# A change to a kernel

A Trainium2 kernel in raw Bass. Each change is traced through the code before it is run; then its result is given, and at the end why.

## The inputs

From the reference program:

~~~python
kernel_name = 'mk_vit_tower_d1_tok_img256_2c0ea5'
~~~

The reference program's inputs, by name, type and shape:

~~~text
x: float32 [4, 64, 512, 64]
L0_tok_W: float32 [256, 1152]
L0_attn_W_qkv: float32 [256, 768]
L0_attn_b_qkv: float32 [768]
L0_attn_W_out: float32 [256, 256]
L0_attn_b_out: float32 [256]
L0_ffn_router_w: float32 [8, 256]
L0_ffn_w1: float32 [8, 256, 256]
L0_ffn_b1: float32 [8, 256]
L0_ffn_w2: float32 [8, 256, 256]
L0_ffn_b2: float32 [8, 256]
~~~

## The kernel

This version passes the check below. Parts that the changes do not touch are left out, as marked.

~~~python
from contextlib import ExitStack
import concourse.bass as bass
from concourse import mybir
F32 = mybir.dt.float32
F32R = mybir.dt.float32r
F16 = mybir.dt.float16
I32 = mybir.dt.int32
U32 = mybir.dt.uint32
ALU = mybir.AluOpType
ACT = mybir.ActivationFunctionType
AX = mybir.AxisListType
ds = bass.ds
P = 128
B, C, T, V = 4, 64, 512, 64
D = 256
E = 8
PATCH, STRIDE = 16, 8
NPATCH = T // STRIDE
NT = V * NPATCH
TILES = NT // P
ALL = B * TILES
CHUNK_TILES = 4
CHUNKS = TILES // CHUNK_TILES
CT = CHUNK_TILES * P
KC = C * PATCH // P
ROWS = CT // V * STRIDE // 2 + STRIDE // 2
XC = ROWS * V
XQ = XC // 4
DC = D // P
FREQ = [(0, f) for f in range(PATCH // 2 + 1)] + [(1, f) for f in range(1, PATCH // 2)]
KW = len(FREQ) * C // P
WS = 64.0
KS = 256.0
EPS_LN, EPS_DIV, EPS_NORM = 1e-5, 1e-7, 1e-12
BLOCK = 256
NBLOCKS = 2 * (B * NT // BLOCK + E - 1)
LIST_BLOCKS = B * NT // BLOCK
CAP = B * NT + BLOCK
LISTS = 2 * E
XR = 2 * D + 8
RING = 12
TR = 6
LEAD = TILES + 8
HA = 8
STEPS = ALL + LEAD + 13
SETS = [(0, NBLOCKS // 2), (NBLOCKS // 2, NBLOCKS // 2)]
LATE_COUNT = STEPS - 4
YR = 6
SETUP_LOADS = 16
UC = 3
assert sum(n for _, n in SETS) == NBLOCKS and (SETS[0][1] - E + 1) * BLOCK >= B * NT and YR == 2 * UC
assert LATE_COUNT == ALL + LEAD + 9
def build(nc, a, out):
    ctx = ExitStack()
    with ctx:
        def sb(name, shape, dt, of=ctx):
            return of.enter_context(nc.sbuf_tensor(name, shape, dt))
        def sem(name):
            return ctx.enter_context(nc.semaphore(name))
        xs_rows = [nc.dram_tensor(f"xs_rows{x}", (E * CAP, XR // 2), F32, kind="Internal").ap() for x in range(2)]
        h_rows = nc.dram_tensor("h_rows", (B * NT, D), F32, kind="Internal").ap()
# ... lines 62 to 113 left out
        before = sb("before", [P, LISTS], F16)
# ... lines 115 to 123 left out
        gate = sb("gate", [P, YR, 2], F32)
# ... lines 125 to 182 left out
        xT = [xT_all[:, n] for n in range(UC)]
# ... lines 184 to 187 left out
        def tail(rows, x, dt=F32):
            return rows[:, :, 2 * D:XR].bitcast(dt)[:, :, x]
        def turned(x, d, t, n=1):
            at = t % LEAD * P
            return xnT[:, x, d, at:at + n * P]
        bank = [ctx.enter_context(nc.psum_tensor(f"bank{n}", [P, 512], F32)) for n in range(8)]
        def half(n, s):
            return bank[n][:, D * s:D * s + D]
        logits_at = bank[4][:, 0:4 * E]
# ... lines 197 to 217 left out
        kx_kept, kx_turned, kxT_kept = sem("kx_kept"), sem("kx_turned"), sem("kxT_kept")
        norms_made, norms_rooted, m_summed, m_ready = (
            sem("norms_made"), sem("norms_rooted"), sem("m_summed"), sem("m_ready"))
        p2_made, p1_made, q_rooted = sem("p2_made"), sem("p1_made"), sem("q_rooted")
        p2_used, p1_used, r_q_made = sem("p2_used"), sem("p1_used"), sem("r_q_made")
        var2_made, sd2_made, rstd2_made = sem("var2_made"), sem("sd2_made"), sem("rstd2_made")
# ... lines 224 to 227 left out
        sel_made, ranks_made, slots_made, before_made = (
            sem("sel_made"), sem("ranks_made"), sem("slots_made"), sem("before_made"))
        ranks_read = sem("ranks_read")
        stage_in = [sem(f"stage_in{n}") for n in range(3)]
        w_hi_made, w_lo_made = sem("w_hi_made"), sem("w_lo_made")
        counts_made, blocks_made = sem("counts_made"), sem("blocks_made")
        spare_in, pads_made, pads_stored = sem("spare_in"), sem("pads_made"), sem("pads_stored")
        xg_in = [sem(f"xg_in{n}") for n in range(UC)]
        xg_turned, xT_made = sem("xg_turned"), sem("xT_made")
        up_made, gelu_made, g_split = sem("up_made"), sem("gelu_made"), sem("g_split")
        down_made, y_made = sem("down_made"), sem("y_made")
        rows_summed, base_made = sem("rows_summed"), sem("base_made")
        y_stored = [sem(f"y_stored{n}") for n in range(UC)]
        tanh_made, gates_made = sem("tanh_made"), sem("gates_made")
        def all_meet(eng, k):
            settled(eng)
            eng.drain().then_inc(phase_end, 1)
            eng.wait_ge(phase_end, 5 * k)
            settled(eng)
        def settled(eng):
            eng.sem_inc(waited, 1)
        def three(eng, o, hi, lo, w_hi, w_lo, first, last, free=False):
            eng.matmul(o, hi, w_hi, start=first, stop=False, skip_group_check=free)
            eng.matmul(o, lo, w_hi, start=False, stop=False, skip_group_check=free)
            return eng.matmul(o, hi, w_lo, start=False, stop=last, skip_group_check=free)
        def before_last(i):
            return 32 * ((i - UC) // UC)
        SLOTS = range(NBLOCKS + 3)
        def second(n):
            return n >= SETS[1][0]
        def pieces_at(s):
            return [j for j in (2 * s, 2 * s + 1) if 0 <= j < 10]
        def chain_at(s):
            b, k = divmod(s - TILES, TILES)
            return (b, k) if s >= TILES and b < B else (None, None)
        ALONE = LEAD - 4
        def turn_at(t):
            return half(7 if t < ALONE else 1, 0)
        LAST = (B - 1) * TILES
        def p2_at(u):
            return half(2 if u >= LAST and u % 2 else 6, 0)
        def p1_at(u):
            return half(3 if u >= LAST and u % 2 else 7, 0)
        def p_free(u):
            return u - 1 if u >= LAST + 2 else u
        def row_tile(t):
            return slice(t * P, t * P + P)
        block = ctx.enter_context(nc.Block())
        @block.sync
        def _(sp):
            def load(o, i):
                sp.dma_start(o, i).then_inc(loaded, 16)
            for t, name in ((ident[:], "ident"), (x_raw[:, 0, 0:P], "tri"), (x_raw[:, 0, 128:256], "coef"),
                            (x_raw[:, 0, 256:320], "pair")):
                sp.dma_start(t, a["c_" + name]).then_inc(coef_loaded, 16)
            sp.dma_start(scr[:, 0:2048].rearrange("p (q d) -> p q d", q=KW), a["w_tok"]).then_inc(w_tok_loaded, 16)
            for name, t in (("pick", pick), ("iota_e", iota_e), ("region0", region0),
                            ("thr", thr), ("upto", upto), ("iota_b", iota_b), ("ids_0", ids_0),
# ... lines 286 to 299 left out
            def load_x(c, q):
                sp.wait_ge(x_hi_done, 4 * (c - 1) + q + 1)
                sp.wait_ge(x_lo_done, 4 * (c - 1) + q + 1)
                sp.dma_start(x_raw[:, q, :], a["x"][c][:, q * XQ:(q + 1) * XQ]).then_inc(x_in[q], 16)
            def spill(t):
                sp.wait_ge(h_kept, t + 1)
                sp.dma_start(h_rows[row_tile(t), :], h_a[:, t % HA, :]).then_inc(h_spilled[t % HA], 16)
            def load_h(t):
                sp.wait_ge(h_spilled[t % HA], 16 * (t // HA) + 16)
                if t >= RING:
                    sp.wait_ge(xn2_made, t - RING + 1)
                sp.dma_start(h_b[:, t % RING, :], h_rows[row_tile(t), :]).then_inc(h_in[t % RING], 16)
# ... lines 312 to 328 left out
            def tiles_landed(ring, each, first, last):
                for t in range(first, last):
                    sp.wait_ge(ring[t % RING], each * (t // RING + 1))
            def store_pads(slot):
                sp.wait_ge(pads_made, 1)
                for l in range(slot * E, slot * E + E):
                    at = sp.value_load(pad_u[0:1, l:l + 1], min_val=0, max_val=E * CAP - BLOCK)
                    sp.dma_start(xs_rows[slot][ds(at, BLOCK), :].rearrange("(h p) d -> p h d", p=P), nothing).then_inc(pads_stored, 16)
                sp.dma_start(xs_rows[slot][E * CAP - BLOCK:E * CAP, :]
                             .rearrange("(h p) d -> p h d", p=P), nothing).then_inc(pads_stored, 16)
            def load_block(n):
# ... lines 340 to 347 left out
                if n >= UC:
                    sp.wait_ge(xg_turned, n - UC + 1)
                    sp.wait_ge(gates_made, n - UC + 1)
                    sp.wait_ge(base_made, min(n - UC + 1, SETS[1][0]))
                settled(sp)
                at = sp.value_load(row_u[0:1, n:n + 1], min_val=0, max_val=E * CAP - BLOCK)
                sp.dma_start(xg32[n % UC].rearrange("p (h d) -> p h d", h=2),
                             xs_rows[int(second(n))][ds(at, BLOCK), :].rearrange("(h p) d -> p h d", p=P)).then_inc(xg_in[n % UC], 16)
            def slot(n):
                if n == 0:
                    load_block(0)
                    load_block(1)
                if n + 2 < NBLOCKS:
                    load_block(n + 2)
                if n == 0:
                    store_pads(1)
# ... lines 364 to 378 left out
            for n in range(UC):
                sp.wait_ge(y_stored[n], 32 * len(range(n, NBLOCKS, UC)))
        @block.tensor
        def _(pe):
# ... lines 383 to 406 left out
            def turn(t):
                pe.wait_ge(xn_made, t + 1)
                if 1 <= t < ALONE:
                    pe.wait_ge(xnT_hi_made, t)
                    pe.wait_ge(xnT_lo_made, t)
                if t >= ALONE:
                    pe.wait_ge(k2_made, t)
                for d in range(DC):
                    mm = pe.transpose(turn_at(t)[:, d * P:d * P + P], xn32[:, t % 2, d * P:d * P + P], ident[:, :])
                mm.then_inc(xn_turned, 1)
            def keys(t):
                pe.wait_ge(xnT_hi_made, t + 1)
                pe.wait_ge(xnT_lo_made, t + 1)
                if t >= 1:
                    pe.wait_ge(k2_made, t)
                o = half(1, 1)
                for d in range(DC):
                    three(pe, o, turned(0, d, t), turned(1, d, t), w_k[:, 0, d, :], w_k[:, 1, d, :], d == 0, False)
                pe.matmul(o, first2[:, :], row_k[:, :], start=False, stop=True).then_inc(k_made, 1)
            def add_kx(t):
                pe.wait_ge(k2_hi_made, t + 1)
                pe.wait_ge(k2_lo_made, t + 1)
                if t % TILES == 0 and t > 0:
                    pe.wait_ge(kx_kept, t // TILES)
                for c in range(DC):
                    hi, lo = [k[:, t % 2, c * P:c * P + P] for k in (k2_hi, k2_lo)]
                    mm = three(pe, bank[2 + c][:, 0:D + 1], hi, lo, xn_hi[:, t % 4, 0:D + 1], xn_lo[:, t % 4, 0:D + 1],
                               t % TILES == 0, t % TILES == TILES - 1, free=True)
                mm.then_inc(kx_added, 1)
            def queries(G):
                if G >= 1:
                    pe.wait_ge(q_rooted, G)
                if G >= 4:
                    pe.wait_ge(ranks_read, G - 3)
                for f in range(DC):
                    for d in range(DC):
                        w_hi, w_lo = [w_q[:, x, d, f * P:f * P + P] for x in range(2)]
                        mm = three(pe, bank[4 + f][:, :], w_hi, w_lo, turned(0, d, 4 * G, 4), turned(1, d, 4 * G, 4),
                                   d == 0, d == 1)
                mm.then_inc(q_made, 1)
            def sum_norms(G):
                pe.wait_ge(q4_split, G + 1)
                pe.wait_ge(q2_made, G + 1)
                if G % CHUNKS == 0:
                    pe.wait_ge(norms_rooted, G // CHUNKS + 1)
                for t in range(4):
                    o = s4_at[:, 2 * t:2 * t + 2]
                    pe.matmul(o, q4_hi[:, t * P:t * P + P], ones_r[:, :], start=True, stop=False)
                    mm = pe.matmul(o, q4_lo[:, t * P:t * P + P], ones_r[:, :], start=False, stop=True)
                mm.then_inc(s4_made, 1)
            def product_2(u):
                b = u // TILES
                if u % TILES == 0:
                    pe.wait_ge(m_ready, b + 1)
                pe.wait_ge(q2_split, u + 1)
                if u >= 1:
                    pe.wait_ge(p2_used, p_free(u))
                for c in range(DC):
                    mm = three(pe, p2_at(u), q2_hi[:, u % 2, c, :], q2_lo[:, u % 2, c, :], m_at[:, b % 2, 0, c, :],
                               m_at[:, b % 2, 1, c, :], c == 0, c == 1)
                mm.then_inc(p2_made, 1)
            def product_1(u):
                if u == 0:
                    pe.wait_ge(xnT_hi_made, ALONE)
                    pe.wait_ge(xnT_lo_made, ALONE)
                if u >= 1:
                    pe.wait_ge(p1_used, p_free(u))
                if u == LAST:
                    pe.wait_ge(kx_kept, B)
                o = p1_at(u)
                for d in range(DC):
                    three(pe, o, turned(0, d, u), turned(1, d, u), w_vo[:, 0, d, :], w_vo[:, 1, d, :], d == 0, False)
                pe.matmul(o, first2[:, :], row_o[:, :], start=False, stop=True).then_inc(p1_made, 1)
# ... lines 480 to 513 left out
            def route(G):
                pe.wait_ge(xn2T_made, 4 * G + 4)
                if G + 3 < ALL // 4:
                    pe.wait_ge(q2_made, G + 4)
                if G >= 1:
                    pe.wait_ge(ranks_read, G)
                for t in range(4 * G, 4 * G + 4):
                    o = logits_at[:, E * (t % 4):E * (t % 4) + E]
                    for d in range(DC):
                        hi, lo = [xn2T[:, t % TR, (2 * x + d) * P:(2 * x + d) * P + P] for x in range(2)]
                        mm = three(pe, o, hi, lo, w_r[:, 0, d, :], w_r[:, 1, d, :], d == 0, d == 1)
                mm.then_inc(logits_made, 1)
            def ranks(G):
                pe.wait_ge(sel_made, G + 1)
                if G >= 1:
                    pe.wait_ge(before_made, G)
                lists = hot[:].rearrange("p t s e -> p t (s e)")
                pe.matmul(ranks_at, earlier[:, :], lists, start=True, stop=False)
                for t in range(3):
                    pe.matmul(ranks_at[:, t + 1:4, :], ones16[:, :], lists[:, t, :].unsqueeze(1).to_broadcast([P, 3 - t, LISTS]),
                              start=False, stop=False)
                pe.matmul(ranks_at, ones16[:, :], before[:, :].unsqueeze(1).to_broadcast([P, 4, LISTS]), start=False, stop=True)\
                  .then_inc(ranks_made, 1)
            def turn_kx(b):
# ... lines 538 to 541 left out
                for c in range(DC):
                    for d in range(DC):
                        mm = pe.transpose(bank[0][:, d * D + c * P:d * D + c * P + P], kxs[:, c, d * P:d * P + P], ident[:, :])
                mm.then_inc(kx_turned, 1)
                pe.wait_ge(k4_added, (b + 1) * TILES)
# ... lines 547 to 551 left out
            def sum_m(b):
                pe.wait_ge(kxT_kept, b + 1)
                pe.wait_ge(h_kept, min(b * TILES + TILES + 8, ALL))
                if b >= 1:
                    pe.wait_ge(xn2T_made, (b + 1) * TILES - LEAD + 2)
                for c in range(DC):
                    for d in range(DC):
                        mm = pe.matmul(half(0, c), kxT[:, d * D + c * P:d * D + c * P + P], w_vo32[:, d, :],
                                       start=d == 0, stop=d == 1)
                mm.then_inc(m_summed, 1)
            def count(o, chunks):
                pe.wait_ge(before_made, chunks)
                pe.matmul(o[:, 0:LISTS], ones16[:, :], before[:, :], start=True, stop=True).then_inc(counts_made, 1)
            def turn_block(n):
                if n == 0:
                    pe.wait_ge(m_ready, B)
                if n >= 1:
                    pe.wait_ge(xT_made, n)
                pe.wait_ge(xg_in[n % UC], 16 * (n // UC) + 16)
                o = bank[0][:, :].bitcast(F16)
                for hh in range(2):
                    for x in range(4):
                        mm = pe.transpose(o[:, x * BLOCK + hh * P:x * BLOCK + hh * P + P],
                                          xg[n % UC][:, hh, x * P:x * P + P], ident16[:, :])
                mm.then_inc(xg_turned, 1)
            def expert(n):
                return pe.value_load(blk_e[0:1, n:n + 1], min_val=0, max_val=E - 1)
            def up(n, e):
                if n == 0:
                    pe.wait_ge(w_lo_made, 10)
                    pe.wait_ge(xn2T_made, ALL)
                    pe.wait_ge(p2_used, ALL)
                    pe.wait_ge(p1_used, ALL)
                pe.wait_ge(xT_made, n + 1)
                if n >= 2:
                    pe.wait_ge(gelu_made, n - 1)
                for f in range(DC):
                    for d in range(DC):
                        w_hi, w_lo = [w_1[:, x, ds(e, 1), d, f * P:f * P + P].rearrange("p o n -> p (o n)")
                                      for x in range(2)]
                        mm = three(pe, half(1 + n % 2, f), w_hi, w_lo, xT[n % UC][:, d, :], xT[n % UC][:, 2 + d, :],
                                   d == 0, d == 1)
                mm.then_inc(up_made, 1)
            def down(n, e):
                pe.wait_ge(g_split, n + 1)
                if n >= 1:
                    pe.wait_ge(y_made, n)
                for hh in range(2):
                    o = half(3, hh)
                    for f in range(DC):
                        hi, lo = [x[n % UC][:, f * BLOCK + hh * P:f * BLOCK + hh * P + P] for x in (g_hi, g_lo)]
                        w_hi, w_lo = [w_2[:, x, ds(e, 1), f, :].rearrange("p o n -> p (o n)") for x in range(2)]
                        three(pe, o, hi, lo, w_hi, w_lo, f == 0, False)
                    mm = pe.matmul(o, first2[:, :], row_2[:, ds(e, 1), :].rearrange("p o n -> p (o n)"),
                                   start=False, stop=True)
                mm.then_inc(down_made, 1)
            expert_of = {}
            def slot(n):
                if n < NBLOCKS:
                    turn_block(n)
                if 0 <= n - 1 < NBLOCKS:
                    expert_of[n - 1] = expert(n - 1)
                    up(n - 1, expert_of[n - 1])
                if 0 <= n - 2 < NBLOCKS:
                    down(n - 2, expert_of[n - 2])
            for s in range(STEPS):
# ... lines 618 to 655 left out
        def _(act):
            def w_tok_high(j):
                act.wait_ge(w_made, j + 1)
                for k in (2 * j, 2 * j + 1):
                    ins = act.activation(w_tok[:, 0, k, :], half(j, k % 2), ACT.Copy)
                ins.then_inc(w_kept, 1)
            w_tok_high(0)
            w_tok_high(1)
            for q in range(4):
                act.wait_ge(x_in[q], 16)
                act.activation(x_hi[:, 0, q * XQ:(q + 1) * XQ], x_raw[:, q, :], ACT.Copy).then_inc(x_hi_done, 1)
            w_tok_high(2)
            w_tok_high(3)
            act.wait_ge(w_made, KC // 2 + 2)
            act.activation(w_vo32[:], bank[4][:, :].rearrange("p (c n) -> p c n", c=DC), ACT.Copy)
            act.activation(bvo[:], half(5, 0), ACT.Copy).then_inc(w_kept, 1)
            all_meet(act, 1)
            def normalise(t):
                act.wait_ge(rstd_made, t // 4 + 1)
                if t >= 2:
                    act.wait_ge(xn_turned, t - 1)
                    act.wait_ge(xn_lo_made, t - 1)
                if t >= 4:
                    act.wait_ge(kx_added, t - 3)
                settled(act)
                act.activation(xn32[:, t % 2, :], h_a[:, t % HA, :], ACT.Identity, scale=rstd[:, t % 4:t % 4 + 1],
                               bias=norm_by[:, t % 4:t % 4 + 1]).then_inc(xn_made, 1)
                act.wait_ge(xn_made, t + 1)
                act.activation(xn_hi[:, t % 4, 0:D], xn32[:, t % 2, :], ACT.Copy).then_inc(xn_hi_made, 1)
            def keys_high(t):
                act.wait_ge(k_scaled, t + 1)
                if t >= 2:
                    act.wait_ge(kx_added, t - 1)
                act.activation(k2_hi[:, t % 2, :], k2[:, t % 2, :], ACT.Copy, scale=k_scale[:, t % 2:t % 2 + 1])\
                   .then_inc(k2_hi_made, 1)
            def fourth_keys(t):
                if t >= 2:
                    act.wait_ge(k4_added, t - 1)
                act.activation(k4[:, t % 2, :], k2[:, t % 2, :], ACT.Square, scale=k_scale[:, t % 2:t % 2 + 1])\
                   .then_inc(k4_made, 1)
            def x_high(c, q):
                act.wait_ge(x_in[q], 16 * c + 16)
                if c >= 2:
                    act.wait_ge(h_made, 4 * (c - 1))
                act.activation(x_hi[:, c % 2, q * XQ:(q + 1) * XQ], x_raw[:, q, :], ACT.Copy).then_inc(x_hi_done, 1)
            def keep_h(g):
                act.wait_ge(h_made, g + 1)
                if g >= LEAD + 6:
                    act.wait_ge(xn2_turned, g - LEAD - 5)
                if g >= HA:
                    act.wait_ge(h_spilled[g % HA], 16 * (g // HA))
                act.activation(h_a[:, g % HA, :], half(0, 0), ACT.Copy).then_inc(h_kept, 1)
            def xnT_high(t):
                act.wait_ge(xn_turned, t + 1)
                if t >= LEAD:
                    act.wait_ge(p1_made, t - LEAD + 1)
                at = t % LEAD * P
                act.activation(xnT[:, 0, :, at:at + P], turn_at(t).rearrange("p (c t) -> p c t", c=DC), ACT.Copy)\
                   .then_inc(xnT_hi_made, 1)
            def square_keys(t):
                act.wait_ge(k_made, t + 1)
                if t >= 2:
                    act.wait_ge(k2_lo_made, t - 1)
                act.activation(k2[:, t % 2, :], half(1, 1), ACT.Square, scale=1.0 / WS, accum_out=k2s[:, t % 2:t % 2 + 1])\
                   .then_inc(k2_made, 1)
            def squares(G):
                act.wait_ge(q_made, G + 1)
                if G >= 2:
                    act.wait_ge(q2_split, 4 * (G - 1))
                for f in range(DC):
                    ins = act.activation(q2[:, G % 2, f, :], bank[4 + f][:, :], ACT.Square, scale=1.0 / WS,
                                         bias=col_q[:, f:f + 1])
                ins.then_inc(q2_made, 1)
            def fourth_powers(G):
                act.wait_ge(q2_made, G + 1)
                if G >= 1:
                    act.wait_ge(q4_summed, G)
                if G % CHUNKS == 1:
                    act.wait_ge(m_ready, G // CHUNKS + 1)
                act.activation(q4[:].rearrange("p c t -> p (c t)"), q2[:, G % 2].rearrange("p c t -> p (c t)"), ACT.Square)\
                   .then_inc(q4_made, 1)
            def q4_high(G):
                act.wait_ge(q4_summed, G + 1)
                if G >= 1:
                    act.wait_ge(s4_made, G)
                act.activation(q4_hi[:], q4s[:], ACT.Copy).then_inc(q4_hi_made, 1)
            def q2_high(u):
                act.wait_ge(q2_made, u // 4 + 1)
                if u >= 2:
                    act.wait_ge(p2_made, u - 1)
                at = u % 4 * P
                act.activation(q2_hi[:, u % 2], q2[:, u // 4 % 2, :, at:at + P], ACT.Copy).then_inc(q2_hi_made, 1)
            def root_norms(G):
                act.wait_ge(s4_made, G + 1)
                if G >= 1:
                    act.wait_ge(r_q_made, G)
                act.activation(q_n[:, :], s4_at[:, 0:8:2], ACT.Sqrt).then_inc(q_rooted, 1)
            def normalise_2(t):
                s = t % 4
                act.wait_ge(rstd2_made, t // 4 + 1)
                if t >= 2:
                    act.wait_ge(xn2_lo_made, t - 1)
                settled(act)
                act.activation(xn2_32[:, t % 2, :], h_b[:, t % RING, :], ACT.Identity, scale=rstd2[:, s:s + 1],
                               bias=norm_by2[:, s:s + 1]).then_inc(xn2_made, 1)
            def finish_rows(t):
                act.wait_ge(xn2_made, t + 1)
                if t >= RING:
                    act.wait_ge(rows_stored[t % RING], 32 * (t // RING))
                act.activation(xrow[:, t % RING, 0:D], xn2_32[:, t % 2, :], ACT.Copy).then_inc(xn2_hi_made, 1)
            def keep_turned(t):
                act.wait_ge(xn2_turned, t + 1)
                if t >= TR:
                    act.wait_ge(logits_made, (t - TR) // 4 + 1)
                act.activation(xn2T[:, t % TR, :], half(0, 1).bitcast(F16), ACT.Copy).then_inc(xn2T_made, 1)
            def weights_high(j):
                act.wait_ge(stage_in[j % 3], 16 * (j // 3) + 16)
                w, e = (w_1, w_2)[j % 2], (j - 2) // 2 * 2
                act.activation(w[:, 0, e:e + 2].rearrange("p e c d -> p (e c d)"), stage[j % 3], ACT.Copy, scale=WS)\
                   .then_inc(w_hi_made, 1)
            def gelu(n):
                e = act.value_load(blk_e[0:1, n:n + 1], min_val=0, max_val=E - 1)
                act.wait_ge(up_made, n + 1)
                if n >= UC:
                    act.wait_ge(g_split, n - UC + 1)
                for f in range(DC):
                    ins = act.activation(g32[n % UC][:, f * BLOCK:f * BLOCK + BLOCK], half(1 + n % 2, f), ACT.Gelu,
                                         scale=1.0 / WS, bias=col_1[:, ds(e, 1), f:f + 1].rearrange("p o n -> p (o n)"))
                ins.then_inc(gelu_made, 1)
            def tanh(n):
                act.wait_ge(xg_in[n % UC], 16 * (n // UC) + 16)
                if n >= YR:
                    act.wait_ge(gates_made, n - YR + 1)
                act.activation(tanh_g[:, n % YR, :], tail(xg[n % UC], 0), ACT.Tanh, scale=0.5 / WS).then_inc(tanh_made, 1)
            def keep_y(n):
                act.wait_ge(down_made, n + 1)
                act.wait_ge(gates_made, n + 1)
                if n >= YR:
                    act.wait_ge(y_stored[n % UC], before_last(n))
                for hh in range(2):
                    ins = act.activation(y[n % YR][:, hh * D:hh * D + D], half(3, hh), ACT.Copy,
                                         scale=gate[:, n % YR, hh:hh + 1])
                ins.then_inc(y_made, 1)
            def base(n):
                r = n % YR
                act.wait_ge(rows_summed, n + 1)
                for hh in range(2):
                    o = y[r][:, hh * D:hh * D + D]
                    ins = act.activation(o, o, ACT.Identity, scale=tail(xg[n % UC], 2)[:, hh:hh + 1],
                                         bias=tail(xg[n % UC], 3)[:, hh:hh + 1])
                ins.then_inc(base_made, 1)
            def slot(n):
                if n == 1:
                    act.wait_ge(blocks_made, 1)
                    settled(act)
                if n == SETS[1][0] + 1:
                    act.wait_ge(blocks_made, 2)
                    settled(act)
                if 0 <= n - 1 < NBLOCKS:
                    gelu(n - 1)
                if n < NBLOCKS:
                    tanh(n)
                if 0 <= n - 1 < SETS[1][0]:
                    base(n - 1)
                if SETS[1][0] <= n - 2 < NBLOCKS:
                    keep_y(n - 2)
            for s in range(STEPS):
                u = s - LEAD
                if 0 <= u - 5 < ALL:
                    normalise_2(u - 5)
                if 0 <= s - 6 < ALL:
                    keys_high(s - 6)
                if 0 <= s - 4 < ALL:
                    normalise(s - 4)
                if 0 <= s - 6 < ALL:
                    fourth_keys(s - 6)
# ... lines 832 to 864 left out
                if k == 6:
                    act.wait_ge(kx_turned, b + 1)
                    act.wait_ge(q4_summed, b * CHUNKS + 1)
                    act.activation(kxT[:], bank[0][:, :], ACT.Copy).then_inc(kxT_kept, 1)
                    act.wait_ge(norms_made, b + 1)
                    act.activation(minv[:, 0, :], norms_at[:, 0:4:2], ACT.Sqrt).then_inc(norms_rooted, 1)
                for j in pieces_at(s - ALL - 9):
                    if j >= 2:
# ... lines 873 to 877 left out
        def _(dve):
# ... lines 879 to 902 left out
            for c in range(DC):
                ins = dve.tensor_copy(scr[:, 5652 + c * P:5652 + c * P + P], bv_col[:, 2 + c:3 + c].to_broadcast([P, P]))
            ins.then_inc(coef_made, 1)
            dve.tensor_scalar(first2[:, :], ones16[:, :], pick[:, 0:1], None, ALU.mult)
            dve.drain()
# ... lines 908 to 930 left out
            def split(hi, lo, x):
                dve.drain()
                dve.tensor_copy(hi, x)
                dve.drain()
                dve.tensor_tensor(lo, x, hi, ALU.subtract)
            def rows(o, x, hi, lo):
                split(hi, lo, x)
                dve.drain()
                dve.tensor_scalar(o, hi, pick[:, 0:1], None, ALU.mult)
                dve.drain()
                dve.scalar_tensor_tensor(out=o, in0=lo, scalar=pick[:, 1:2], in1=o, op0=ALU.mult, op1=ALU.add)
# ... lines 942 to 947 left out
            def w_tok_low(j):
                dve.wait_ge(w_kept, j + 1)
                for k in (2 * j, 2 * j + 1):
                    dve.tensor_tensor(w_tok[:, 1, k, :], half(j, k % 2), w_tok[:, 0, k, :].bitcast(F32), ALU.subtract)
# ... lines 952 to 968 left out
            def variances(mv, st, made):
                dve.drain()
                for s in range(4):
                    ins = dve.bn_aggr(mv[:, s, :], st[:, s, :])
                ins.then_inc(made, 1)
            def scales(sd, rstd, norm_by, mv, rooted, value, made):
                dve.wait_ge(rooted, value)
                dve.reciprocal(rstd[:, :], sd[:, :])
                dve.drain()
                dve.scalar_tensor_tensor(out=norm_by[:, :], in0=mv[:, :, 0], scalar=-1.0, in1=rstd[:, :],
                                         op0=ALU.mult, op1=ALU.mult).then_inc(made, 1)
            def scales_back(G):
                dve.wait_ge(sd2_made, G + 1)
                dve.tensor_scalar(back2[:, G % 2, :, 0], sd2[:, :], 1.0, None, ALU.add)
                dve.tensor_copy(back2[:, G % 2, :, 1], mv2[:, :, 0])
            def xn_low(t):
                dve.wait_ge(xn_hi_made, t + 1)
                dve.tensor_tensor(xn_lo[:, t % 4, 0:D], xn32[:, t % 2, :], xn_hi[:, t % 4, 0:D], ALU.subtract)\
                   .then_inc(xn_lo_made, 1)
            def k2_low(t):
                dve.wait_ge(k2_hi_made, t + 1)
                dve.scalar_tensor_tensor(out=k2_lo[:, t % 2, :], in0=k2[:, t % 2, :], scalar=k_scale[:, t % 2:t % 2 + 1],
                                         in1=k2_hi[:, t % 2, :], op0=ALU.mult, op1=ALU.subtract).then_inc(k2_lo_made, 1)
            def x_low(c, q):
                dve.wait_ge(x_hi_done, 4 * c + q + 1)
                dve.tensor_tensor(x_lo[:, c % 2, q * XQ:(q + 1) * XQ], x_raw[:, q, :],
                                  x_hi[:, c % 2, q * XQ:(q + 1) * XQ].bitcast(F32), ALU.subtract).then_inc(x_lo_done, 1)
            def h_stats(g):
                dve.wait_ge(h_kept, g + 1)
                settled(dve)
                dve.bn_stats(st[:, g % 4, :], h_a[:, g % HA, :])
            def xnT_low(t):
                dve.wait_ge(xnT_hi_made, t + 1)
                at = t % LEAD * P
                dve.tensor_tensor(xnT[:, 1, :, at:at + P], turn_at(t).rearrange("p (c t) -> p c t", c=DC),
                                  xnT[:, 0, :, at:at + P], ALU.subtract).then_inc(xnT_lo_made, 1)
            def key_scale(t):
                s = t % 2
                dve.wait_ge(k2_made, t + 1)
                dve.tensor_scalar(k_eps[:, :], k2s[:, s:s + 1], EPS_DIV, 1.0 / KS, ALU.add, ALU.mult)
                dve.drain()
                if t >= 2:
                    dve.wait_ge(k4_made, t - 1)
                dve.reciprocal(k_scale[:, s:s + 1], k_eps[:, :]).then_inc(k_scaled, 1)
            def keep_kx(b):
                dve.wait_ge(kx_added, (b + 1) * TILES)
                if b >= 1:
                    dve.wait_ge(kx_turned, b)
                settled(dve)
                for c in range(DC):
                    ins = dve.tensor_copy(kxs[:, c, :], bank[2 + c][:, 0:D + 1])
                ins.then_inc(kx_kept, 1)
            def sum_q4(G):
                dve.wait_ge(q4_made, G + 1)
                dve.tensor_tensor(q4s[:], q4[:, 0, :], q4[:, 1, :], ALU.add).then_inc(q4_summed, 1)
            def q4_low(G):
                dve.wait_ge(q4_hi_made, G + 1)
                dve.tensor_tensor(q4_lo[:], q4s[:], q4_hi[:].bitcast(F32), ALU.subtract).then_inc(q4_split, 1)
            def q2_low(u):
                dve.wait_ge(q2_hi_made, u + 1)
                at = u % 4 * P
                dve.tensor_tensor(q2_lo[:, u % 2], q2[:, u // 4 % 2, :, at:at + P], q2_hi[:, u % 2].bitcast(F32),
                                  ALU.subtract).then_inc(q2_split, 1)
            def invert_norms(b):
                dve.wait_ge(norms_rooted, b + 1)
                dve.tensor_scalar(minv[:, 1, :], minv[:, 0, :], 1.0 / KS, EPS_NORM, ALU.mult, ALU.max)
                dve.drain()
                dve.reciprocal(minv[:, 0, :], minv[:, 1, :])
                dve.drain()
                dve.tensor_scalar(minv[:, 1, :], minv[:, 0, :], 1.0 / (KS * float(NT) ** 0.5), None, ALU.mult)
            def make_m(b):
# ... lines 1040 to 1047 left out
                for c in range(DC):
                    ins = dve.scalar_tensor_tensor(out=m_at[:, b % 2, 1, c, :], in0=m32[:, c, :], scalar=minv[:, 1, c:c + 1],
                                                   in1=m_at[:, b % 2, 0, c, :].bitcast(F32), op0=ALU.mult, op1=ALU.subtract)
                ins.then_inc(m_ready, 1)
            def add_attention(u):
                hi_ = h_b[:, u % RING, :]
# ... lines 1054 to 1066 left out
            def scales_of_queries(G):
                dve.wait_ge(q_rooted, G + 1)
                dve.tensor_scalar(q_guard[:, :], q_n[:, :], EPS_NORM * EPS_DIV, None, ALU.max)
                dve.drain()
                dve.reciprocal(r_q[:, :], q_guard[:, :]).then_inc(r_q_made, 1)
            def xn2_low(t):
                dve.wait_ge(xn2_hi_made, t + 1)
                dve.tensor_tensor(xrow[:, t % RING, D:2 * D], xn2_32[:, t % 2, :], xrow[:, t % RING, 0:D], ALU.subtract)\
                   .then_inc(xn2_lo_made, 1)
            def choose(G):
# ... lines 1077 to 1083 left out
                for s in range(4):
                    ins = dve.max_index(top_i[:, s, :], top[:, s, :], logits_at[:, E * s:E * s + E])
                ins.then_inc(logits_read, 1)
                dve.tensor_tensor(tail(rows, 0), top[:, :, 0], top[:, :, 1], ALU.subtract)
                dve.tensor_copy(tail(rows, 1, U32), ids_f[:, :])
# ... lines 1089 to 1097 left out
            def read_ranks(G):
                dve.wait_ge(ranks_made, G + 1)
                dve.tensor_tensor(pos[:, :, :], ranks_at, region0[:, :].unsqueeze(1).to_broadcast([P, 4, LISTS]), ALU.add)\
                   .then_inc(ranks_read, 1)
# ... lines 1102 to 1114 left out
            def weights_low(j):
                w, e = (w_1, w_2)[j % 2], (j - 2) // 2 * 2
                dve.wait_ge(w_hi_made, j - 1)
                dve.scalar_tensor_tensor(out=w[:, 1, e:e + 2].rearrange("p e c d -> p (e c d)"), in0=stage[j % 3], scalar=WS,
                                         in1=w[:, 0, e:e + 2].rearrange("p e c d -> p (e c d)"),
                                         op0=ALU.mult, op1=ALU.subtract).then_inc(w_lo_made, 1)
            def biases_down(j):
                hi, lo = [g[:].rearrange("p n d -> p (n d)")[:, 0:4 * D] for g in (g_hi_all, g_lo_all)]
                dve.wait_ge(stage_in[j % 3], 16 * (j // 3) + 16)
                dve.tensor_scalar(stage[j % 3], stage[j % 3], WS, None, ALU.mult)
                rows(row_2[:, j * 4:j * 4 + 4, :].rearrange("p e d -> p (e d)"), stage[j % 3], hi, lo)
                dve.drain().then_inc(w_lo_made, 1)
            def keep_counts(o):
                dve.wait_ge(counts_made, 1)
                settled(dve)
                dve.tensor_copy(cnt[:, :, 0:E], o[:, 0:LISTS].rearrange("p (s e) -> p s e", s=2))
                dve.drain()
                dve.tensor_tensor(pad_u[:, :].rearrange("p (s e) -> p s e", s=2), cnt[:, :, 0:E],
                                  region0[:, :].rearrange("p (s e) -> p s e", s=2), ALU.add).then_inc(pads_made, 1)
# ... lines 1134 to 1147 left out
            N = SETS[0][1]
            ge, ge_by = [ge_all[:, n, :].rearrange("p (n e) -> p n e", e=E) for n in range(2)]
            row0, n_valid = [per_block_all[:, n, :] for n in range(2)]
            def per_block(o, by):
                dve.drain()
                dve.tensor_tensor(ge_by, ge, by.unsqueeze(1).to_broadcast([P, N, E]), ALU.mult)
                dve.drain()
                dve.tensor_reduce(o, ge_by, AX.X, ALU.add)
            def block_rows(k):
                now = slice(k * N, k * N + N)
                dve.tensor_tensor(ge, iota_b[:, :].unsqueeze(2).to_broadcast([P, N, E]),
                                  cum[:, :].unsqueeze(1).to_broadcast([P, N, E]), ALU.is_ge)
                per_block(row0, adj[:, 0, :])
                dve.drain()
                dve.scalar_tensor_tensor(out=row0, in0=iota_b[:, :], scalar=float(BLOCK), in1=row0, op0=ALU.mult, op1=ALU.add)
                dve.tensor_reduce(b_e[:, now], ge, AX.X, ALU.add)
                dve.drain()
                dve.tensor_scalar(row_u[:, now], row0, float(E * CAP - BLOCK), None, ALU.min)
                dve.tensor_scalar(blk_e[:, now], b_e[:, now], float(E - 1), None, ALU.min)
                dve.drain().then_inc(blocks_made, 1)
# ... lines 1168 to 1178 left out
                dve.drain()
                dve.tensor_scalar(mask[:, now, :], valid, -1.0, None, ALU.mult)
                dve.tensor_scalar(invalid, valid, -1.0, 1.0, ALU.mult, ALU.add)
                if k == 0:
                    dve.wait_ge(spare_in, 16)
                dve.drain()
                dve.tensor_tensor(spare_u[:, now, :], invalid, spare[:, now, :], ALU.mult)
                dve.drain()
            def turned_block(n):
                dve.wait_ge(xg_turned, n + 1)
                if n >= UC:
                    dve.wait_ge(up_made, n - UC + 1)
                dve.tensor_copy(xT[n % UC].rearrange("p c t -> p (c t)"), bank[0][:, :].bitcast(F16)).then_inc(xT_made, 1)
            def split_g(n):
                s = n % UC
                dve.wait_ge(gelu_made, n + 1)
                if n >= UC:
                    dve.wait_ge(down_made, n - UC + 1)
                dve.tensor_copy(g_hi[s], g32[s])
                dve.drain()
                dve.tensor_tensor(g_lo[s], g32[s], g_hi[s], ALU.subtract).then_inc(g_split, 1)
            def gates(n):
                s, r = n % UC, n % YR
                if n >= YR:
                    dve.wait_ge(y_stored[s], before_last(n))
                dve.wait_ge(tanh_made, n + 1)
                dve.tensor_scalar(gate[:, r, :], tanh_g[:, r, :], (-0.5 if second(n) else 0.5) / WS, 0.5 / WS, ALU.mult, ALU.add)
                dve.tensor_tensor(kept_id[:, :], tail(xg[s], 1, U32), mask[:, n, :].bitcast(U32), ALU.bitwise_and)
                dve.drain()
                dve.tensor_tensor(row_at[:, r, :], kept_id[:, :], spare_u[:, n, :], ALU.bitwise_or).then_inc(gates_made, 1)
            def sum_rows(n):
                x = xg[n % UC]
                dve.tensor_tensor(y[n % YR].rearrange("p (h d) -> p h d", h=2), x[:, :, 0:D], x[:, :, D:2 * D], ALU.add)\
                   .then_inc(rows_summed, 1)
            def add_expert(n):
                r = n % YR
                dve.wait_ge(base_made, n + 1)
                dve.wait_ge(down_made, n + 1)
                for hh in range(2):
                    o = y[r][:, hh * D:hh * D + D]
                    ins = dve.scalar_tensor_tensor(out=o, in0=half(3, hh), scalar=gate[:, r, hh:hh + 1], in1=o,
                                                   op0=ALU.mult, op1=ALU.add)
                ins.then_inc(y_made, 1)
            def slot(n):
                if n < NBLOCKS:
                    turned_block(n)
                if 0 <= n - 1 < NBLOCKS:
                    split_g(n - 1)
                if n < NBLOCKS:
                    gates(n)
                if n < SETS[1][0]:
                    sum_rows(n)
                if 0 <= n - 2 < SETS[1][0]:
                    add_expert(n - 2)
                if n == 4:
                    block_counts(1)
                if n == 8:
                    block_rows(1)
                if n == 12:
                    block_masks(1)
            for s in range(STEPS):
                u = s - LEAD
                b, k = chain_at(s)
                if k == 6:
# ... lines 1243 to 1249 left out
                if s == LATE_COUNT + 1:
                    dve.memset(nothing, 0.0)
                    dve.wait_ge(kx_added, ALL)
                    dve.wait_ge(k4_added, ALL)
                    keep_counts(bank[7])
                    block_counts(0)
                    block_rows(0)
# ... lines 1257 to 1304 left out
                for j in pieces_at(s - ALL - 9):
                    if j >= 2:
                        weights_low(j)
                    else:
                        biases_down(j)
            for n in SLOTS:
# ... lines 1311 to 1313 left out
        def _(pool):
            all_meet(pool, 1)
            def add_k4(t):
                p = t // TILES % 2
                pool.wait_ge(k4_made, t + 1)
                if t % TILES == 0:
                    if t >= 2 * TILES:
                        pool.wait_ge(norms_made, t // TILES - 1)
                    settled(pool)
                    pool.tensor_copy(k4acc[:, p, :], k4[:, t % 2, :]).then_inc(k4_added, 1)
                else:
                    pool.wait_ge(k4_added, t)
                    settled(pool)
                    pool.tensor_tensor(k4acc[:, p, :], k4acc[:, p, :], k4[:, t % 2, :], ALU.add).then_inc(k4_added, 1)
            def scatter(t):
                pool.wait_ge(slots_made, t // 4 + 1)
                settled(pool)
                for x in range(2):
                    pool.indirect_dma_start(xs_rows[x], bass.IndirectOffsetOnAxis(slot_u[:, t // 4 % 2, t % 4, x:x + 1], 0),
                                            xrow[:, t % RING, :].bitcast(F32), None).then_inc(rows_stored[t % RING], 16)
            def add_block(n):
                r = n % YR
                pool.wait_ge(y_made, n + 1)
                if n == SETS[1][0]:
                    for x in range(UC):
                        pool.wait_ge(y_stored[x], 32 * len(range(x, n, UC)))
                elif n >= UC:
                    pool.wait_ge(y_stored[n % UC], 32 * (n // UC))
                settled(pool)
                for hh in range(2):
                    pool.indirect_dma_start(out, bass.IndirectOffsetOnAxis(row_at[:, r, hh:hh + 1], 0),
                                            y[r][:, hh * D:hh * D + D], None,
                                            compute_op=ALU.add if second(n) else ALU.bypass)\
                        .then_inc(y_stored[n % UC], 16)
            for s in range(STEPS):
                u = s - LEAD
# ... lines 1350 to 1353 left out
            for n in SLOTS[3:]:
                add_block(n - 3)
            all_meet(pool, 2)
def kernel(x, L0_tok_W, L0_attn_W_qkv, L0_attn_b_qkv, L0_attn_W_out, L0_attn_b_out, L0_ffn_router_w,
           L0_ffn_w1, L0_ffn_b1, L0_ffn_w2, L0_ffn_b2):
# ... lines 1359 to 1361 left out
    def cols(w, n):
        return w.reshape(n, P, -1).transpose(1, 0, 2)
    x = np.asarray(x)
    xp = np.pad(x, ((0, 0), (0, 0), (0, PATCH - STRIDE), (0, 0)), mode="edge")
# ... lines 1366 to 1414 left out
    ins = {k: nc.dram_tensor(k + "_in", v.shape, F32, kind="ExternalInput").ap() for k, v in arrays.items()}
    out = nc.dram_tensor("out", (B * NT + UC * BLOCK, D), F32, kind="ExternalOutput").ap()
# ... lines 1417 to 1421 left out
~~~

## The check

Each version is built for the chip and then run in the instruction-level simulator with its race detector on. The run must end, and the outputs must be finite and agree with the reference within bounds. A version can fail by a data race, a semaphore race, a deadlock, NaN or inf, wrong values, a read of memory that it has not written, or a refusal by the build. The simulator fills memory that was never written with NaN and refuses most reads of bytes that still belong to an earlier tile.

## Change 1, to the kernel above

~~~diff
--- before.py
+++ after.py
@@ -270,6 +270,10 @@
             return half(3 if u >= LAST and u % 2 else 7, 0)
         def p_free(u):
             return u - 1 if u >= LAST + 2 else u
+        def block_turn_at(n):
+            return bank[5 * (n % 2)][:, :].bitcast(F16)
+        def down_at(n, hh):
+            return half(3 * (1 + n % 2), hh)
         def row_tile(t):
             return slice(t * P, t * P + P)
         block = ctx.enter_context(nc.Block())
@@ -565,10 +569,13 @@
             def turn_block(n):
                 if n == 0:
                     pe.wait_ge(m_ready, B)
-                if n >= 1:
-                    pe.wait_ge(xT_made, n)
+                if n == 1:
+                    pe.wait_ge(q_rooted, ALL // 4)
+                    pe.wait_ge(norms_rooted, B)
+                if n >= 2:
+                    pe.wait_ge(xT_made, n - 1)
                 pe.wait_ge(xg_in[n % UC], 16 * (n // UC) + 16)
-                o = bank[0][:, :].bitcast(F16)
+                o = block_turn_at(n)
                 for hh in range(2):
                     for x in range(4):
                         mm = pe.transpose(o[:, x * BLOCK + hh * P:x * BLOCK + hh * P + P],
@@ -594,10 +601,10 @@
                 mm.then_inc(up_made, 1)
             def down(n, e):
                 pe.wait_ge(g_split, n + 1)
-                if n >= 1:
-                    pe.wait_ge(y_made, n)
+                if n >= 2:
+                    pe.wait_ge(y_made, n - 1)
                 for hh in range(2):
-                    o = half(3, hh)
+                    o = down_at(n, hh)
                     for f in range(DC):
                         hi, lo = [x[n % UC][:, f * BLOCK + hh * P:f * BLOCK + hh * P + P] for x in (g_hi, g_lo)]
                         w_hi, w_lo = [w_2[:, x, ds(e, 1), f, :].rearrange("p o n -> p (o n)") for x in range(2)]
@@ -793,9 +800,14 @@
                 if n >= YR:
                     act.wait_ge(y_stored[n % UC], before_last(n))
                 for hh in range(2):
-                    ins = act.activation(y[n % YR][:, hh * D:hh * D + D], half(3, hh), ACT.Copy,
+                    ins = act.activation(y[n % YR][:, hh * D:hh * D + D], down_at(n, hh), ACT.Copy,
                                          scale=gate[:, n % YR, hh:hh + 1])
                 ins.then_inc(y_made, 1)
+            def turned_block(n):
+                act.wait_ge(xg_turned, n + 1)
+                if n >= UC:
+                    act.wait_ge(up_made, n - UC + 1)
+                act.activation(xT[n % UC].rearrange("p c t -> p (c t)"), block_turn_at(n), ACT.Copy).then_inc(xT_made, 1)
             def base(n):
                 r = n % YR
                 act.wait_ge(rows_summed, n + 1)
@@ -811,12 +823,14 @@
                 if n == SETS[1][0] + 1:
                     act.wait_ge(blocks_made, 2)
                     settled(act)
+                if n < SETS[1][0]:
+                    turned_block(n)
                 if 0 <= n - 1 < NBLOCKS:
                     gelu(n - 1)
                 if n < NBLOCKS:
                     tanh(n)
-                if 0 <= n - 1 < SETS[1][0]:
-                    base(n - 1)
+                if n < SETS[1][0]:
+                    base(n)
                 if SETS[1][0] <= n - 2 < NBLOCKS:
                     keep_y(n - 2)
             for s in range(STEPS):
@@ -1188,7 +1202,7 @@
                 dve.wait_ge(xg_turned, n + 1)
                 if n >= UC:
                     dve.wait_ge(up_made, n - UC + 1)
-                dve.tensor_copy(xT[n % UC].rearrange("p c t -> p (c t)"), bank[0][:, :].bitcast(F16)).then_inc(xT_made, 1)
+                dve.tensor_copy(xT[n % UC].rearrange("p c t -> p (c t)"), block_turn_at(n)).then_inc(xT_made, 1)
             def split_g(n):
                 s = n % UC
                 dve.wait_ge(gelu_made, n + 1)
@@ -1208,6 +1222,9 @@
                 dve.tensor_tensor(row_at[:, r, :], kept_id[:, :], spare_u[:, n, :], ALU.bitwise_or).then_inc(gates_made, 1)
             def sum_rows(n):
                 x = xg[n % UC]
+                dve.wait_ge(xg_in[n % UC], 16 * (n // UC) + 16)
+                if n >= YR:
+                    dve.wait_ge(y_stored[n % UC], before_last(n))
                 dve.tensor_tensor(y[n % YR].rearrange("p (h d) -> p h d", h=2), x[:, :, 0:D], x[:, :, D:2 * D], ALU.add)\
                    .then_inc(rows_summed, 1)
             def add_expert(n):
@@ -1216,18 +1233,18 @@
                 dve.wait_ge(down_made, n + 1)
                 for hh in range(2):
                     o = y[r][:, hh * D:hh * D + D]
-                    ins = dve.scalar_tensor_tensor(out=o, in0=half(3, hh), scalar=gate[:, r, hh:hh + 1], in1=o,
+                    ins = dve.scalar_tensor_tensor(out=o, in0=down_at(n, hh), scalar=gate[:, r, hh:hh + 1], in1=o,
                                                    op0=ALU.mult, op1=ALU.add)
                 ins.then_inc(y_made, 1)
             def slot(n):
-                if n < NBLOCKS:
+                if SETS[1][0] <= n < NBLOCKS:
                     turned_block(n)
+                if n < SETS[1][0]:
+                    sum_rows(n)
                 if 0 <= n - 1 < NBLOCKS:
                     split_g(n - 1)
                 if n < NBLOCKS:
                     gates(n)
-                if n < SETS[1][0]:
-                    sum_rows(n)
                 if 0 <= n - 2 < SETS[1][0]:
                     add_expert(n - 2)
                 if n == 4:
~~~

### Trace

1. Hunks in order.
 - New helpers: `block_turn_at(n)` is bank 0 for even n and bank 5 for odd n. `down_at(n, hh)` is bank 3 for even n and bank 6 for odd n.
 - `turn_block`: the `xT_made` wait falls from n to n-1 and starts at n=2. New waits at n==1 on `q_rooted` and `norms_rooted`.
 - `down`: the `y_made` wait falls from n to n-1, and the output moves to `down_at`.
 - `keep_y` reads `down_at`.
 - ScalarE gains its own `turned_block`, which increments `xT_made` for n < SETS[1][0]. `base` runs at slot n instead of n+1.
 - VectorE `turned_block` reads `block_turn_at` and runs only for the second set. `sum_rows` moves before `split_g` and gains waits on `xg_in` and `y_stored`. `add_expert` reads `down_at`.

2. Constants. NT = 64*64 = 4096, so B*NT/BLOCK = 64. NBLOCKS = 2*(64+7) = 142 and SETS[1][0] = 71. UC = 3, YR = 6.

3. Can bank 5 be overwritten at n=1 while earlier work reads it? `queries` writes banks 4 and 5, and `squares` reads them on ScalarE before the later `root_norms`. The wait `pe.wait_ge(q_rooted, ALL // 4)` covers all 32 groups, because ScalarE is strict FIFO. The norms are covered by `norms_rooted` at B. The definition of `ranks_at` is left out, so its bank is not settled here.

4. Can bank 6 be reused by `down(1)` too early? `up(0)` waits `p2_used` and `p1_used` at ALL, and precedes it on PE. That covers the p2 area in bank 6, which is `half(6, 0)`.

5. Double buffering of the transposes. `turn_block(2)` writes bank 0 after `xT_made >= 1`, the copy of block 0. `turn_block(3)` writes bank 5 after `xT_made >= 2`. Middle trip, n=40: bank 0, last read for block 38, needs count 39 = n-1. The counts are right as long as increments arrive in block order.

6. Are the operands legal? ScalarE reads fp16 from PSUM and writes fp16 `xT` in SBUF. Reads of any dtype are allowed there, and `keep_turned` has the same form. A [P,1024] fp16 view fits one 2 KiB bank.

7. Deadlock at the first slots? ScalarE slot 0: `turned_block(0)` needs `xg_turned` 1, then `tanh(0)`, then `base(0)`, which needs `rows_summed` 1. VectorE slot 0 now starts with `sum_rows(0)`, needing only `xg_in[0]` at 16. Slot 2 on VectorE: `sum_rows(2)`, `split_g(1)`, `gates(2)`, `add_expert(0)`. The last needs `down_made` 1, and `down(0)` needs `g_split` 1 from slot 1. There is no cycle. `load_block(n+2)` needs `base_made` at n, which is now available a slot sooner.

8. `sum_rows(6)` rewrites `y[0]`. It waits for `y_stored[0]` at `before_last(6)` = 32*(3//3) = 32, which is block 0 stored by both of its scatters. For n=70: `y_stored[1]` at 32*(67//3) = 704, which is 22 blocks 1,4,...,64. Block 64 is n-6, as needed. The xg source is guarded by the new `xg_in` wait.

9. Two engines now increment `xT_made`. Can VectorE's increment for block 71 precede ScalarE's for block 70? PE may turn block 71 with `xT_made >= 70`, so PE alone does not order them. VectorE reaches `turned_block(71)` only after `gates(70)`, which waits `tanh_made` at 71. `tanh(70)` follows `turned_block(70)` in ScalarE's slot 70, and that queue is strict FIFO. The handover of `xT_made` is therefore ordered by `dve.wait_ge(tanh_made, n + 1)`.

10. The same question for `y_made`: `add_expert` on VectorE increments it for blocks 0..70, and `keep_y` on ScalarE for 71..141. Before the change, `down(71)` waited `y_made >= 71`, so `keep_y(71)`, waiting `down_made` 72, always followed `add_expert(70)`. Now `down(71)` waits only `pe.wait_ge(y_made, n - 1)` = 70, satisfied by `add_expert(69)`. Does another wait restore the order?
 - ScalarE slot 73: `gelu(72)` waits `up_made` 73 and `g_split` 70. `tanh(73)` waits `gates_made` 68. `keep_y(71)` waits `down_made` 72, `gates_made` 72 and `y_stored[2]` at 32*(68//3) = 704, blocks 2..65.
 - VectorE slot 72: `turned_block(72)`, `split_g(71)`, `gates(72)`, then `add_expert(70)`.
 - PE slot 73: `turn_block(73)` needs `xT_made` 72. `up(72)` needs `xT_made` 73, given by `turned_block(72)`. `down(71)` needs `g_split` 72, given by `split_g(71)`. All of these precede `add_expert(70)`.
 - SP: `load_block(73)` needs `xg_turned` 71, `gates_made` 71 and `base_made` 71. None of them follows `add_expert(70)` either.

11. Consequence. The increments of `y_made` by `add_expert(70)` and `keep_y(71)` are unordered. From 70, either can make 71. GpSimd's `add_block(70)` waits `pool.wait_ge(y_made, n + 1)` = 71, and `down(72)` on PE also waits 71. ScalarE's increment can satisfy both while VectorE is still reading bank 3 and writing `y[4]`. The block-71 work uses bank 6 and `y[5]`, so those two operations themselves do not conflict. The shared semaphore is the fault.

12. Could `add_block` ordering on GpSimd hide it? `keep_y(71)` does not wait for block 70's store, since 70 % 3 = 1 and it waits on slot 2. The special wait at n == SETS[1][0] is on the GpSimd side, behind `add_block(70)`, and orders only the second set's scatters. It does not delay ScalarE.

13. Remaining places: `g_hi`/`g_lo` reuse is still held by `down_made` n-2, `xT` reuse by `up_made` n-2, and `gate` reuse by `y_stored`. These close. Left-out code in `load_block` and the block routines is not relied on.

14. Weighing: the two-bank rotation works inside each set, and the `xT_made` handover is saved by the tanh/gates chain. The `y_made` handover at blocks 70/71 has no such chain. A wait for 71 can be met by different engines' increments, so the expected first report is a semaphore race. The bank 3 and `y[4]` data races are what follows from it.

Verdict before the run: it fails with a semaphore race (chance of passing: 6 in 100).

### Result

The version failed with a semaphore race.

~~~text
SemaphoreRace: Activation (I-38765) increments semaphore 221:y_made from 71 to 72 and is not ordered after Pool (I-51810)'s wait for it >= 71, which can be met by DVE (I-48665) (incremented it to 71) and also by this update: on hardware the wait may pass after either.
~~~

## Trying a fix

Steps 10 and 11 found this: Activation's 71-to-72 is `keep_y(71)`, DVE's increment to 71 is `add_expert(70)`, and Pool's wait is `add_block(70)`. `keep_y(71)` must follow the 71st increment. One wait there also protects `down(72)` and keeps two-bank rotation.

~~~diff
--- before.py
+++ after.py
@@ -800,4 +800,6 @@
                 if n >= YR:
                     act.wait_ge(y_stored[n % UC], before_last(n))
+                if n == SETS[1][0]:
+                    act.wait_ge(y_made, n)
                 for hh in range(2):
                     ins = act.activation(y[n % YR][:, hh * D:hh * D + D], down_at(n, hh), ACT.Copy,
~~~

ScalarE adds its first `y_made` increment only after VectorE's 71, so waits for 71 count `add_expert(70)` alone; later increments follow in ScalarE order. Deadlock is unlikely: `add_expert(70)`, in VectorE slot 72, needs `gelu_made` 72, `tanh_made` 73 and `base_made` 71, all issued before ScalarE's slot-73 `keep_y(71)`. The `xT_made` handover already has the `tanh_made` chain. Left-out bank users remain the main risk of a hidden second fault. Chance of passing: 88 in 100.

The patched version passed the check.

The run confirms the patch in the simulator; the patched version was not run on a chip. It cures the fault and keeps the two-bank rotation, giving up only the overlap of `keep_y(71)` with `add_expert(70)`. In the cause, "also protects `down(72)`" does not hold: `down(72)` first waits `g_split` 73, given in VectorE slot 73 after `add_expert(70)`, so its count and bank 3 were already safe.

## Why change 1 failed

An increment that a `wait_ge` did not count is safe when ordered after the wait, or after the increments that the wait counted. `keep_y` had neither order. Before the change the full count in `down`, `pe.wait_ge(y_made, n)`, supplied the second through `down_made`.

A chip can be harmed (not run). The engines run in parallel and synchronise only through semaphores, as the Trainium skill's architecture page says, so Pool could scatter `y[4]` before VectorE has added the expert term.

The trace in hindsight. The forecast before the first run was right. Step 10 decided it, and its numbers recount correctly: `y_made` 70, `g_split` 72, `down_made` 72. Step 11 is partly false where ScalarE's increment "can satisfy both while VectorE is still reading bank 3", and step 14 repeats it with "The bank 3 and `y[4]` data races": by the `g_split` 73 wait, only Pool's read of `y[4]` is exposed. Step 3 leaves the bank of `ranks_at` open, and step 6 takes the dtype of `xT` from unprinted lines; the passing run supports both in the simulator only. It also bears out step 9, since the patched version still shares `xT_made` between two engines.

To carry over. When a change loosens a wait, check each semaphore that more than one engine increments: the old wait may have been what ordered one engine's increment after those that a wait elsewhere counts.
